# A change to a kernel

A Trainium2 kernel in Tile for eight cores. Each change is traced through the code before it is run; then its result is given, and at the end why.

## The inputs

From the reference program:

~~~python
kernel_name = 'mk_flamingo_gated_d1_seqx_r4_896e5e'
~~~

The reference program's inputs, by name, type and shape, before any split over the cores:

~~~text
x: bfloat16 [32, 256, 256]
ctx_1024: bfloat16 [32, 256, 256]
g_xattn: bfloat16 [1]
g_ffn: bfloat16 [1]
L0_xattn_Wq: bfloat16 [256, 256]
L0_xattn_bq: bfloat16 [256]
L0_xattn_Wk: bfloat16 [256, 256]
L0_xattn_bk: bfloat16 [256]
L0_xattn_Wv: bfloat16 [256, 256]
L0_xattn_bv: bfloat16 [256]
L0_xattn_Wo: bfloat16 [256, 256]
L0_xattn_bo: bfloat16 [256]
L0_ffn_w_gate: bfloat16 [768, 256]
L0_ffn_w_up: bfloat16 [768, 256]
L0_ffn_w_down: bfloat16 [256, 768]
~~~

## The kernel

This version passes the check below.

~~~python
import numpy as np
import ml_dtypes
import concourse.bass as bass
from concourse import mybir
from concourse.kernels.custom_comms.operand import get_peer_info
from concourse.libnrt import PhysicalAddress, logical_to_physical_core_id
F32 = mybir.dt.float32
BF = mybir.dt.bfloat16
I16 = mybir.dt.int16
U16 = mybir.dt.uint16
I8 = mybir.dt.int8
ALU = mybir.AluOpType
ACTF = mybir.ActivationFunctionType
AX = mybir.AxisListType
G8 = [list(range(8))]
W = 178
QMAX = 32767.0
def input_shard_spec():
    c = ("core_a", "core_b", "hbm")
    return {"x": (c, None, None), "ctx_1024": (c, None, None), "L0_ffn_w_gate": (c, None), "L0_ffn_w_up": (c, None), "L0_ffn_w_down": (None, c)}
def _consts():
    bf = ml_dtypes.bfloat16
    p = np.arange(128)
    ident = np.eye(128)
    perm = np.zeros((128, 128))
    perm[p, p ^ 8] = 1.0
    inv = 1.0 / 10000.0 ** (np.arange(0, 16, 2) / 16.0)
    f = np.arange(256)[:, None] * inv[None, :]
    emb = np.concatenate([f, f], -1)
    cos, sin = np.cos(emb).T, np.sin(emb).T
    sin = sin * np.where(np.arange(16) < 8, -1.0, 1.0)[:, None]
    cos, sin = np.tile(cos, (8, 1)), np.tile(sin, (8, 1))
    j = np.arange(W)
    m0 = (np.abs(p[:, None] - j[None]) <= 50)
    m1 = (np.abs(p[:, None] + 50 - j[None]) <= 50)
    mneg = np.where(np.concatenate([m0, m1], 1), 0.0, -240000.0)
    ones = np.zeros((128, 2, 32))
    ones[:, 0, :16] = 1
    ones[:, 1, 16:] = 1
    big = np.concatenate([ident, perm, cos, sin, mneg, ones.reshape(128, 64)], 1).astype(bf)
    me = ((p // 16) % 2 == 0)
    f32 = np.concatenate([ident, np.stack([me, ~me], 1)], 1).astype(np.float32)
    return np.ascontiguousarray(big), np.ascontiguousarray(f32)
def kernel(tc, ins, outs):
    nc = tc.nc
    V, S, P, T = nc.vector, nc.scalar, nc.gpsimd, nc.tensor
    out = outs[0]
    pid = nc.sync.partition_id()
    big_np, f32_np = _consts()
    cb_d = nc.inline_tensor(big_np, name="cbig")
    cf_d = nc.inline_tensor(f32_np, name="cf32")
    NB = big_np.shape[1]
    with tc.sbuf_pool(name="c", bufs=1) as cp, tc.sbuf_pool(name="w", bufs=3) as wp, tc.psum_pool(name="ps", bufs=1) as pp:
        n = [0]
        def bigps(dt=F32, cols=1024):
            n[0] += 1
            return pp.tile([128, cols], dt, name=f"b{n[0]}", tag="big", bufs=3)
        def sps(shape, dt=F32):
            n[0] += 1
            return pp.tile(shape, dt, name=f"s{n[0]}", tag="g", bufs=2)
        table = [None, None]
        def act(o, i, f, **kw):
            r = S.activation(o, i, f, **kw)
            tc.add_manual_dep(r.ins, table[0].ins.name, mybir.DependencyInfo(mybir.DependencyClass.NoSync, mybir.DependencyReason.DATA), reason="act table")
            table[1] = r
            return r
        def load_table(name):
            r = S.preload_act_table_set(name)
            if table[1] is not None:
                tc.add_manual_dep(r.ins, table[1].ins.name, mybir.DependencyInfo(mybir.DependencyClass.NoSync, mybir.DependencyReason.DATA), reason="act table")
            table[0] = r
        g2 = cp.tile([128, 2], BF, name="g2")
        xt = cp.tile([128, 8, 256], BF, name="xt")
        ct = cp.tile([128, 8, 256], BF, name="ct", tag="L2")
        wn = cp.tile([128, 4, 2, 256], BF, name="wn")
        cb = cp.tile([128, NB], BF, name="cb")
        cf = cp.tile([128, 130], F32, name="cf")
        b6 = cp.tile([6, 128], BF, name="b6")
        bo = cp.tile([128, 256], BF, name="bo")
        wff = cp.tile([128, 704], BF, name="wff")
        def lw(i, k):
            nc.scalar.dma_start(out=wn[:, i], in_=ins["L0_xattn_" + k].rearrange("(c p) f -> p c f", p=128))
        def lx(dst, k, h):
            nc.sync.dma_start(out=dst[:, 4 * h : 4 * h + 4], in_=ins[k][2 * h : 2 * h + 2].rearrange("b (h p) f -> p (b h) f", p=128))
        nc.sync.dma_start(out=cb[:], in_=cb_d[:, :])
        lw(0, "Wk")
        lx(ct, "ctx_1024", 0)
        lx(xt, "x", 0)
        lw(1, "Wq")
        for i, k in enumerate(("bk", "bq", "bv")):
            nc.gpsimd.dma_start(out=b6[2 * i : 2 * i + 2, :], in_=ins["L0_xattn_" + k].rearrange("(c p) -> c p", p=128))
        lw(2, "Wv")
        nc.sync.dma_start(out=cf[:], in_=cf_d[:, :])
        lx(ct, "ctx_1024", 1)
        lx(xt, "x", 1)
        lw(3, "Wo")
        load_table("natural_log_exp_and_others")
        vp = cp.tile([128, 8, 8, 2, 32], BF, name="vp", tag="L1")
        V.memset(vp[:], 0.0)
        V.memset(wff[96:128, 0:512], 0.0)
        for i, k in enumerate(("g_xattn", "g_ffn")):
            nc.gpsimd.dma_start(out=g2[:, i : i + 1], in_=ins[k][:].partition_broadcast(128))
        nc.gpsimd.dma_start(out=bo[:], in_=ins["L0_xattn_bo"][:].partition_broadcast(128))
        for i, k in enumerate(("w_gate", "w_up")):
            nc.gpsimd.dma_start(out=wff[0:96, i * 256 : i * 256 + 256], in_=ins["L0_ffn_" + k][:, :])
        nc.gpsimd.dma_start(out=wff[:, 512:704].rearrange("p (c f) -> p c f", f=96), in_=ins["L0_ffn_w_down"].rearrange("(c p) f -> p c f", p=128))
        ident, perm = cb[:, 0:128], cb[:, 128:256]
        tab = cb[:, 256:768].rearrange("p (v f) -> p v f", v=2)
        mneg = cb[:, 768 : 768 + 2 * W]
        ones2 = cb[:, 768 + 2 * W : 768 + 2 * W + 64].rearrange("p (a b) -> p a b", a=2)
        identf, me = cf[:, 0:128], cf[:, 128:130]
        onesf = cp.tile([1, 128], F32, name="onesf")
        V.memset(onesf[:], 1.0)
        wT = cp.tile([128, 4, 2, 2, 256], BF, name="wT")
        def wtrans(i, eng):
            nv = 2 if i < 2 else 1
            ps = sps([128, nv * 512], BF)
            for v in range(nv):
                for kc in range(2):
                    for oc in range(2):
                        o = v * 512 + kc * 256 + oc * 128
                        T.transpose(ps[:, o : o + 128], wn[:, i, oc, kc * 128 : kc * 128 + 128], perm if v else ident)
            eng(wT[:, i, 0:nv].rearrange("p v k f -> p (v k f)"), ps[:])
        cT = cp.tile([128, 2, 1024], BF, name="cT", tag="L4")
        xT = cp.tile([128, 2, 1024], BF, name="xT")
        def trans_half(src, dst, h, eng):
            ps = sps([128, 2, 512], BF)
            for kc in range(2):
                for t in range(4):
                    T.transpose(ps[:, kc, t * 128 : t * 128 + 128], src[:, 4 * h + t, kc * 128 : kc * 128 + 128], ident)
            eng(dst[:, :, h * 512 : h * 512 + 512], ps[:])
        def layernorm(src, dst, t0, nt):
            n[0] += 1
            st = cp.tile([128, nt, 6], F32, name=f"st{n[0]}")
            mv = cp.tile([128, nt, 2], F32, name=f"mv{n[0]}")
            rs = cp.tile([128, nt], F32, name=f"rs{n[0]}")
            for t in range(nt):
                V.bn_stats(st[:, t], src[:, t0 + t])
                V.bn_aggr(mv[:, t], st[:, t])
            V.tensor_scalar_add(rs[:], mv[:, :, 1], 1e-5)
            act(rs[:], rs[:], ACTF.Ln)
            act(rs[:], rs[:], ACTF.Exp, scale=-0.5)
            for t in range(nt):
                V.tensor_scalar(out=dst[:, t0 + t], in0=src[:, t0 + t], scalar1=mv[:, t, 0:1], scalar2=rs[:, t : t + 1], op0=ALU.subtract, op1=ALU.mult)
        xn = cp.tile([128, 8, 256], BF, name="xn", tag="L3")
        wtrans(0, S.copy)
        trans_half(ct, cT, 0, S.copy)
        layernorm(xt, xn, 0, 4)
        wtrans(1, V.tensor_copy)
        bps = sps([128, 6], BF)
        T.transpose(bps[:], b6[:], ident[0:6, 0:6])
        bcol = cp.tile([128, 6], BF, name="bcol")
        V.tensor_copy(bcol[:], bps[:])
        bps2 = sps([128, 8])
        T.matmul(bps2[:, 0:4], lhsT=ident, rhs=bcol[:, 0:4], start=True, stop=True)
        T.matmul(bps2[:, 4:8], lhsT=perm, rhs=bcol[:, 0:4], start=True, stop=True)
        bias = cp.tile([128, 2, 4], F32, name="bias")
        V.tensor_copy(bias[:].rearrange("p a b -> p (a b)"), bps2[:])
        kT = cp.tile([128, 2, 1024], BF, name="kT")
        kE = cp.tile([128, 2, 2, 1024], BF, name="kE", tag="L6")
        qT = cp.tile([128, 2, 1024], BF, name="qT")
        def qk(i, h, blk, on_act):
            src, dst = ((cT, kT), (xT, qT))[i]
            hs = slice(h * 512, h * 512 + 512)
            ps = bigps()
            for v in range(2):
                for kc in range(2):
                    T.matmul(ps[:, v * 512 : v * 512 + 512], lhsT=wT[:, i, v, kc, blk * 128 : blk * 128 + 128], rhs=src[:, kc, hs], start=kc == 0, stop=kc == 1)
            t = wp.tile([128, 2, 2, 256], BF, name="t", bufs=3)
            if on_act:
                kb = wp.tile([128, 2, 2, 256], BF, name="kb", bufs=3)
                for v in range(2):
                    act(kb[:, v], ps[:, v * 512 : v * 512 + 512].rearrange("p (a b) -> p a b", a=2), ACTF.Identity, bias=bias[:, v, i * 2 + blk : i * 2 + blk + 1])
                V.tensor_tensor(out=t[:], in0=kb[:], in1=tab.unsqueeze(2).to_broadcast([128, 2, 2, 256]), op=ALU.mult)
            else:
                for v in range(2):
                    V.scalar_tensor_tensor(out=t[:, v], in0=ps[:, v * 512 : v * 512 + 512].rearrange("p (a b) -> p a b", a=2), scalar=bias[:, v, i * 2 + blk : i * 2 + blk + 1], in1=tab[:, v].unsqueeze(1).to_broadcast([128, 2, 256]), op0=ALU.add, op1=ALU.mult)
            d = dst[:, blk, hs]
            V.tensor_add(d.rearrange("p (a b) -> p a b", a=2), t[:, 0], t[:, 1])
            if i == 0:
                for par in range(2):
                    V.tensor_scalar(out=kE[:, par, blk, hs], in0=d, scalar1=me[:, par : par + 1], scalar2=None, op0=ALU.mult)
        def vproj(t0):
            ps = sps([128, 2, 256])
            for t in range(2):
                for kc in range(2):
                    T.matmul(ps[:, t], lhsT=cT[:, kc, (t0 + t) * 128 : (t0 + t) * 128 + 128], rhs=wT[:, 2, 0, kc], start=kc == 0, stop=kc == 1)
            p5 = ps[:].rearrange("p t (a b d) -> p t a b d", b=2, d=16)
            for par in range(2):
                V.tensor_copy(vp[:, t0 : t0 + 2, :, par, par * 16 : par * 16 + 16], p5[:, :, :, par])
        oT = cp.tile([128, 2, 1024], BF, name="oT")
        pex = {}
        def scores(b, blk):
            for par in range(2):
                tiles = [bigps(), bigps()]
                for rg in range(4):
                    o = (rg % 2) * 512
                    T.matmul(tiles[rg // 2][:, o : o + 2 * W], lhsT=ident, rhs=mneg, start=True, stop=False, skip_group_check=True)
                for kt in range(2):
                    for rg in range(4):
                        o = (rg % 2) * 512 + kt * W
                        T.matmul(
                            tiles[rg // 2][:, o : o + W],
                            lhsT=kE[32 * rg : 32 * rg + 32, par, blk, b * 256 + kt * 128 : b * 256 + kt * 128 + 128],
                            rhs=qT[32 * rg : 32 * rg + 32, blk, b * 256 + kt * 78 : b * 256 + kt * 78 + W],
                            start=False, stop=kt == 1, skip_group_check=True,
                        )
                for rp in range(2):
                    e = wp.tile([128, 2, 2 * W], BF, name="e", bufs=10)
                    act(e[:], tiles[rp][:].rearrange("p (a b) -> p a b", a=2)[:, :, 0 : 2 * W], ACTF.Exp, scale=0.25)
                    pex[b, blk, par, rp] = e
        def pvs(b, blk):
            pv = sps([128, 512])
            for par in range(2):
                for kt in range(2):
                    for vd in range(2):
                        for rg in range(4):
                            T.matmul(
                                pv[32 * rg : 32 * rg + 32, vd * 256 + kt * 78 : vd * 256 + kt * 78 + W],
                                lhsT=ones2[:, par] if vd else vp[:, b * 2 + kt, blk * 4 + rg, par],
                                rhs=pex[b, blk, par, rg // 2][:, rg % 2, kt * W : kt * W + W],
                                start=(par == 0 and kt == 0 and vd == 0),
                                stop=(par == 1 and kt == 1 and vd == 1),
                                skip_group_check=True,
                                tile_position=(0, 32 * rg),
                            )
            ln = wp.tile([128, 256], F32, name="ln")
            act(ln[:], pv[:, 256:512], ACTF.Ln)
            act(ln[:], ln[:], ACTF.Exp, scale=-1.0)
            V.tensor_tensor(out=oT[:, blk, b * 256 : b * 256 + 256], in0=pv[:, 0:256], in1=ln[:], op=ALU.mult)
        xb = cp.tile([128, 8, 256], F32, name="xb")
        tbo = cp.tile([128, 256], F32, name="tbo")
        th = cp.tile([128, 2], F32, name="th")
        x1 = cp.tile([128, 8, 256], F32, name="x1")
        xn2 = cp.tile([128, 8, 256], BF, name="xn2")
        xnT = cp.tile([128, 2, 1024], BF, name="xnT")
        st1 = cp.tile([128, 4], F32, name="st1")
        def oproj(b):
            t = 2 * b
            ps = sps([128, 2, 256])
            for u in range(2):
                for blk in range(2):
                    T.matmul(ps[:, u], lhsT=oT[:, blk, (t + u) * 128 : (t + u) * 128 + 128], rhs=wT[:, 3, 0, blk], start=blk == 0, stop=blk == 1)
            V.scalar_tensor_tensor(out=x1[:, t : t + 2], in0=ps[:], scalar=th[:, 0:1], in1=xb[:, t : t + 2], op0=ALU.mult, op1=ALU.add)
            layernorm(x1, xn2, t, 2)
        def xtrans(b):
            t = 2 * b
            V.tensor_reduce(out=st1[:, b : b + 1], in_=xn2[:, t : t + 2].rearrange("p a b -> p (a b)"), axis=AX.X, op=ALU.max, apply_absolute_value=True)
            ps = sps([128, 2, 256], BF)
            for kc in range(2):
                for u in range(2):
                    T.transpose(ps[:, kc, u * 128 : u * 128 + 128], xn2[:, t + u, kc * 128 : kc * 128 + 128], ident)
            S.copy(xnT[:, :, b * 256 : b * 256 + 256], ps[:])
        qk(0, 0, 0, True)
        trans_half(xn, xT, 0, V.tensor_copy)
        qk(1, 0, 0, True)
        wtrans(2, S.copy)
        scores(0, 0)
        qk(0, 0, 1, True)
        qk(1, 0, 1, True)
        vproj(0)
        scores(0, 1)
        e2 = cp.tile([128, 2], F32, name="e2")
        V.tensor_scalar(out=e2[:], in0=g2[:], scalar1=2.0, scalar2=60.0, op0=ALU.mult, op1=ALU.min)
        act(e2[:], e2[:], ACTF.Exp)
        V.tensor_scalar_add(e2[:], e2[:], 1.0)
        V.reciprocal(e2[:], e2[:])
        V.tensor_scalar(out=th[:], in0=e2[:], scalar1=-2.0, scalar2=1.0, op0=ALU.mult, op1=ALU.add)
        pvs(0, 0)
        wtrans(3, V.tensor_copy)
        ps = sps([128, 256])
        for kc in range(2):
            T.matmul(ps[:], lhsT=bcol[:, 4 + kc : 5 + kc].to_broadcast([128, 128]), rhs=wT[:, 3, 0, kc], start=kc == 0, stop=kc == 1)
        V.tensor_tensor(out=tbo[:], in0=ps[:], in1=bo[:], op=ALU.add)
        V.tensor_scalar(out=tbo[:], in0=tbo[:], scalar1=th[:, 0:1], scalar2=None, op0=ALU.mult)
        P.tensor_tensor(out=xb[:], in0=xt[:], in1=tbo[:].unsqueeze(1).to_broadcast([128, 8, 256]), op=ALU.add)
        layernorm(xt, xn, 4, 4)
        trans_half(ct, cT, 1, V.tensor_copy)
        trans_half(xn, xT, 1, V.tensor_copy)
        vproj(2)
        scores(1, 0)
        pvs(0, 1)
        qk(0, 1, 0, False)
        qk(1, 1, 0, False)
        oproj(0)
        scores(1, 1)
        pvs(1, 0)
        xtrans(0)
        sblk = cp.tile([128, 22], F32, name="sblk")
        sinv = cp.tile([128, 22], F32, name="sinv")
        wq8 = cp.tile([128, 22, 32], I8, name="wq8")
        wdq = cp.tile([128, 704], BF, name="wdq")
        w3 = wff[:].rearrange("p (b k) -> p b k", k=32)
        V.tensor_reduce(out=sblk[:], in_=w3, axis=AX.X, op=ALU.max, apply_absolute_value=True)
        V.tensor_scalar(out=sblk[:], in0=sblk[:], scalar1=1.0 / 7.0, scalar2=1e-12, op0=ALU.mult, op1=ALU.max)
        V.reciprocal(sinv[:], sblk[:])
        V.tensor_tensor(out=wq8[:], in0=w3, in1=sinv[:].unsqueeze(2).to_broadcast([128, 22, 32]), op=ALU.mult)
        V.tensor_tensor(out=wdq[:].rearrange("p (b k) -> p b k", k=32), in0=wq8[:], in1=sblk[:].unsqueeze(2).to_broadcast([128, 22, 32]), op=ALU.mult)
        sgu_w = cp.tile([128, 4, 96], BF, name="sgu_w")
        sd_w = cp.tile([16, 1536], BF, name="sd_w")
        wgu = cp.tile([128, 4, 8, 96], BF, name="wgu")
        wdT = cp.tile([128, 6, 256], BF, name="wdT")
        ps = sps([128, 4, 96], BF)
        for i in range(4):
            T.transpose(ps[:, i], wdq[0:96, i * 128 : i * 128 + 128], ident[0:96, 0:96])
        V.tensor_copy(sgu_w[:], ps[:])
        for hf in range(2):
            ps = sps([16, 768], BF)
            for c in range(3):
                for oc in range(2):
                    o = 512 + oc * 96
                    T.transpose(ps[:, c * 256 + oc * 128 : c * 256 + oc * 128 + 128], wdq[:, o : o + 96].rearrange("p (j c) -> p c j", c=6)[:, 3 * hf + c], ident)
            V.tensor_copy(sd_w[:, hf * 768 : hf * 768 + 768], ps[:])
        wd2 = wdT[:].rearrange("p c f -> p (c f)")
        with tc.collective(replica_groups=G8, shared_outs=[wgu[:], wd2], sems=2) as cc:
            r1, r2 = cc.sems
            i1 = cc.remote_dma_broadcast_einops(wgu[:], sgu_w[:], remote_sem=r1, repeat="R p a f -> S p a R f")
            i2 = cc.remote_dma_broadcast_einops(wd2, sd_w[:], remote_sem=r2, repeat="R j f -> S (R j) f")
            cc.wait_inc(r1, i1, acquire=[wgu[:]])
            cc.wait_inc(r2, i2, acquire=[wd2])
        qk(0, 1, 1, False)
        qk(1, 1, 1, False)
        vproj(4)
        scores(2, 0)
        pvs(1, 1)
        oproj(1)
        scores(2, 1)
        pvs(2, 0)
        xtrans(1)
        vproj(6)
        scores(3, 0)
        pvs(2, 1)
        oproj(2)
        scores(3, 1)
        pvs(3, 0)
        xtrans(2)
        pvs(3, 1)
        oproj(3)
        load_table("exp_and_others")
        xtrans(3)
        def gmax(loc, k):
            nm = f"gm{n[0]}"
            n[0] += 1
            ev = cp.tile([128, 8, k], F32, name=nm + "e")
            lm = cp.tile([128, k], F32, name=nm + "l")
            with tc.collective(replica_groups=G8, shared_outs=[ev[:]], sems=1) as cc:
                (recv,) = cc.sems
                inc = cc.remote_dma_broadcast_einops(ev[:], loc[:], remote_sem=recv, repeat="R p f -> S p R f")
                cc.wait_inc(recv, inc, acquire=[ev[:]])
            V.tensor_reduce(out=lm[:], in_=ev[:].rearrange("p r k -> p k r"), axis=AX.X, op=ALU.max)
            row = cp.tile([1, k], F32, name=nm + "r")
            ps = sps([1, k, 128])
            for i in range(k):
                T.transpose(ps[:, i], lm[:, i : i + 1], identf)
            V.tensor_reduce(out=row[:], in_=ps[:], axis=AX.X, op=ALU.max)
            ps2 = sps([128, k])
            T.matmul(ps2[:], lhsT=onesf[:], rhs=row[:], start=True, stop=True)
            return ps2
        sc = lambda nm: cp.tile([128, 1], F32, name=nm)
        def ts(o, i, s1, s2, op0, op1):
            V.tensor_scalar(out=o[:], in0=i, scalar1=s1, scalar2=s2, op0=op0, op1=op1)
        def absmax(src, acc):
            ab = wp.tile([128, 1024], BF, name="ab", bufs=2)
            V.tensor_scalar(out=ab[:].bitcast(U16), in0=src.bitcast(U16), scalar1=0x7FFF, scalar2=None, op0=ALU.bitwise_and)
            V.tensor_scalar(out=ab[:], in0=ab[:], scalar1=1.0, scalar2=None, op0=ALU.mult, op1=ALU.max, accum_out=acc)
        def redmax(st, nm):
            l = sc(nm)
            V.tensor_reduce(out=l[:], in_=st, axis=AX.X, op=ALU.max)
            return l
        gx = gmax(redmax(st1[:], "l1"), 1)
        sx, isx = sc("sx"), sc("isx")
        ts(sx, gx[:], 1.0 / QMAX, 1e-12, ALU.mult, ALU.max)
        V.reciprocal(isx[:], sx[:])
        xi = cp.tile([128, 2, 1024], I16, name="xi", tag="L2")
        xq = cp.tile([128, 2, 1024], BF, name="xq", tag="L4")
        for h in range(2):
            hs = slice(h * 512, h * 512 + 512)
            V.tensor_scalar(out=xi[:, :, hs], in0=xnT[:, :, hs], scalar1=isx[:], scalar2=None, op0=ALU.mult)
            V.tensor_copy(xq[:, :, hs], xi[:, :, hs])
        gb = cp.tile([128, 2, 6, 1024], BF, name="gb", tag="L5")
        gq = gb[:, 0].bitcast(I16)
        uq = gb[:, 1].bitcast(I16)
        stm = [cp.tile([128, 6], F32, name=f"stm{i}") for i in range(4)]
        def project(i, c):
            ps = bigps()
            for kc in range(2):
                for h in range(2):
                    T.matmul(ps[:, h * 512 : h * 512 + 512], lhsT=wgu[:, i * 2 + kc].rearrange("p r f -> p (r f)").rearrange("p (m c) -> p c m", c=6)[:, c], rhs=xq[:, kc, h * 512 : h * 512 + 512], start=kc == 0, stop=kc == 1)
            S.copy(gb[:, i, c], ps[:])
        def scales(g, nm):
            s, inv, c = sc(nm + "s"), sc(nm + "i"), sc(nm + "c")
            ts(s, g[:], sx[:], 1.0 / QMAX, ALU.mult, ALU.mult)
            ts(s, s[:], 1e-12, None, ALU.max, ALU.bypass)
            V.reciprocal(inv[:], s[:])
            ts(c, inv[:], sx[:], None, ALU.mult, ALU.bypass)
            return s, c
        for c in range(6):
            project(0, c)
            absmax(gb[:, 0, c], stm[0][:, c : c + 1])
        gg = gmax(redmax(stm[0][:], "l2"), 1)
        for c in range(3):
            project(1, c)
            absmax(gb[:, 1, c], stm[1][:, c : c + 1])
        sg, cg = scales(gg, "g")
        hsg, fh = sc("hsg"), sc("fh")
        ts(hsg, sg[:], 0.5, None, ALU.mult, ALU.bypass)
        ts(fh, sg[:], 1.0 / 65536.0, None, ALU.mult, ALU.bypass)
        hb = cp.tile([128, 6, 1024], BF, name="hb", tag="L6")
        for c in range(6):
            V.tensor_scalar(out=gq[:, c], in0=gb[:, 0, c], scalar1=cg[:], scalar2=None, op0=ALU.mult)
            tt = wp.tile([128, 1024], F32, name="tt")
            act(tt[:], gq[:, c], ACTF.Tanh, scale=hsg[:])
            sq = wp.tile([128, 1024], U16, name="sq", bufs=2)
            P.tensor_scalar(out=sq[:], in0=tt[:], scalar1=32768.0, scalar2=32768.0, op0=ALU.mult, op1=ALU.add)
            V.tensor_tensor(out=hb[:, c], in0=gq[:, c], in1=sq[:], op=ALU.mult)
            absmax(hb[:, c], stm[2][:, c : c + 1])
            if c % 2 == 1:
                project(1, 3 + c // 2)
        gh = gmax(redmax(stm[2][:], "l3"), 1)
        for c in range(3, 6):
            absmax(gb[:, 1, c], stm[1][:, c : c + 1])
        gu = gmax(redmax(stm[1][:], "l4"), 1)
        sh, ish, ch = sc("sh"), sc("ish"), sc("ch")
        ts(sh, gh[:], fh[:], 1.0 / QMAX, ALU.mult, ALU.mult)
        ts(sh, sh[:], 1e-12, None, ALU.max, ALU.bypass)
        V.reciprocal(ish[:], sh[:])
        V.tensor_tensor(out=ch[:], in0=fh[:], in1=ish[:], op=ALU.mult)
        hq = hb[:].bitcast(I16)
        for c in range(6):
            V.tensor_scalar(out=hq[:, c], in0=hb[:, c], scalar1=ch[:], scalar2=None, op0=ALU.mult)
        su, cu = scales(gu, "u")
        pb = hb
        for c in range(6):
            if c % 2:
                P.tensor_scalar(out=uq[:, c], in0=gb[:, 1, c], scalar1=cu[:], scalar2=1.0, op0=ALU.mult, op1=ALU.mult)
            else:
                act(uq[:, c], gb[:, 1, c], ACTF.Identity, scale=cu[:])
        for c in range(6):
            V.tensor_tensor(out=pb[:, c], in0=hq[:, c], in1=uq[:, c], op=ALU.mult)
            absmax(pb[:, c], stm[3][:, c : c + 1])
        gp = gmax(redmax(stm[3][:], "l5"), 1)
        fp, so, iso, co, to = sc("fp"), sc("so"), sc("iso"), sc("co"), sc("to")
        V.tensor_tensor(out=fp[:], in0=sh[:], in1=su[:], op=ALU.mult)
        ts(so, gp[:], fp[:], 1.0 / QMAX, ALU.mult, ALU.mult)
        ts(so, so[:], 1e-12, None, ALU.max, ALU.bypass)
        V.reciprocal(iso[:], so[:])
        V.tensor_tensor(out=co[:], in0=fp[:], in1=iso[:], op=ALU.mult)
        V.tensor_tensor(out=to[:], in0=so[:], in1=th[:, 1:2], op=ALU.mult)
        oi = hb[:].bitcast(I16)
        oq = cp.tile([128, 6, 1024], BF, name="oq", tag="L1")
        res = cp.tile([128, 8, 256], BF, name="res", tag="L3")
        every = cp.tile([128, 4, 8, 2, 256], BF, name="every", tag="L5")
        for t in range(4):
            hs = slice(t * 256, t * 256 + 256)
            V.tensor_scalar(out=oi[:, :, hs], in0=pb[:, :, hs], scalar1=co[:], scalar2=None, op0=ALU.mult)
            V.tensor_copy(oq[:, 0:3, hs], oi[:, 0:3, hs])
            S.copy(oq[:, 3:6, hs], oi[:, 3:6, hs])
            ps = sps([128, 2, 256])
            for u in range(2):
                for c in range(6):
                    T.matmul(ps[:, u], lhsT=oq[:, c, (2 * t + u) * 128 : (2 * t + u) * 128 + 128], rhs=wdT[:, c], start=c == 0, stop=c == 5)
            V.scalar_tensor_tensor(out=res[:, 2 * t : 2 * t + 2], in0=ps[:], scalar=to[:], in1=x1[:, 2 * t : 2 * t + 2], op0=ALU.mult, op1=ALU.add)
        with tc.collective(replica_groups=G8, shared_outs=[every[:]], sems=4) as cc:
            for arm in tc.SwitchCoreId([mybir.EngineType.Pool], n=256):
                rank = arm.logical % 8
                phys = [PhysicalAddress.from_phys(logical_to_physical_core_id(arm.logical - rank + r, arm.node_id_4), node_id=arm.node_id_4) for r in range(8)]
                if rank:
                    info = get_peer_info(phys[rank], phys[0])
                    for t in range(4):
                        cc.remote_dma(every[:, t, rank], res[:, 2 * t : 2 * t + 2], remote_sem=cc.sems[t], pid=info.peer_pid, routing_id=info.peer_routing_id, dma_engine_mask=info.peer_dma_mask)
                else:
                    cc.wait_entry_barrier(synchronizes=[every[:]])
                    total = sum(get_peer_info(phys[r], phys[0]).peer_dma_mask.bit_count() for r in range(1, 8))
                    for t in range(4):
                        cc.wait_inc(cc.sems[t], total, acquire=[every[:, t]])
        with tc.If(pid == 0):
            for t in range(4):
                nc.sync.dma_start(out=out[t].rearrange("(h p) f -> p h f", p=128), in_=res[:, 2 * t : 2 * t + 2])
                for r in range(1, 8):
                    nc.sync.dma_start(out=out[r * 4 + t].rearrange("(h p) f -> p h f", p=128), in_=every[:, t, r])
~~~

## The check

Each version is built for the chip and then run in the instruction-level simulator with its race detector on. The run must end, and the outputs must be finite and agree with the reference within bounds. A version can fail by a data race, a semaphore race, a deadlock, NaN or inf, wrong values, a read of memory that it has not written, or a refusal by the build. The simulator fills memory that was never written with NaN and refuses most reads of bytes that still belong to an earlier tile. Tile gives a tile its slot at its first write; tiles of one tag take their slots in the order in which the code first writes them, while other ready work may be reordered; a deadlock over slots is found when the kernel is built. The race detector takes semaphore waits and drains, with what follows from them, as order. Queue order serves between TensorE's matmuls and transposes, except in the row-tile case below; on another engine it does not order a compute instruction's write after an earlier compute instruction's read, whatever the distance. It also counts as data races, when nothing orders them, two engines on one PSUM bank and 32-partition quadrant, reads included; two matmuls from different row tiles of one tiling mode into one bank and quadrant; and two Pool instructions in which different Q7 cores both read or both write the same 16 partitions, the cores being counted from each operand's start partition. A wait on an engine's compute instruction covers its earlier compute instructions. Most reads of SBUF or PSUM bytes last written under another tensor's name are refused, padding included.

## Change 1, to the kernel above

~~~diff
--- before.py
+++ after.py
@@ -394,48 +394,74 @@
             V.reciprocal(inv[:], s[:])
             ts(c, inv[:], sx[:], None, ALU.mult, ALU.bypass)
             return s, c
+        st2 = cp.tile([128, 2], F32, name="st2")
+        def signed(src, acc, op):
+            ab = wp.tile([128, 1024], BF, name="ab", bufs=2)
+            V.tensor_scalar(out=ab[:], in0=src, scalar1=1.0, scalar2=None, op0=ALU.mult, op1=op, accum_out=acc)
+        def ha_scale(g, c_src):
+            ts(sh, g[:], fh[:], 1.0 / QMAX, ALU.mult, ALU.mult)
+            ts(sh, sh[:], 1e-12, None, ALU.max, ALU.bypass)
+            V.reciprocal(ish[:], sh[:])
+            V.tensor_tensor(out=ch[:], in0=fh[:], in1=ish[:], op=ALU.mult)
         for c in range(6):
             project(0, c)
-            absmax(gb[:, 0, c], stm[0][:, c : c + 1])
-        gg = gmax(redmax(stm[0][:], "l2"), 1)
-        for c in range(3):
-            project(1, c)
-            absmax(gb[:, 1, c], stm[1][:, c : c + 1])
-        sg, cg = scales(gg, "g")
+            signed(gb[:, 0, c], stm[0][:, c : c + 1], ALU.max)
+            signed(gb[:, 0, c], stm[2][:, c : c + 1], ALU.min)
+        V.tensor_reduce(out=st2[:, 0:1], in_=stm[0][:], axis=AX.X, op=ALU.max)
+        V.tensor_reduce(out=st2[:, 1:2], in_=stm[2][:], axis=AX.X, op=ALU.min)
+        ts(st2[:, 1:2], st2[:, 1:2], -1.0, None, ALU.mult, ALU.bypass)
+        gg = gmax(st2, 2)
+        gm2, gmx = cp.tile([128, 2], F32, name="gm2"), sc("gmx")
+        V.tensor_copy(gm2[:], gg[:])
+        V.tensor_tensor(out=gmx[:], in0=gm2[:, 0:1], in1=gm2[:, 1:2], op=ALU.max)
+        sg, cg = scales(gmx, "g")
         hsg, fh = sc("hsg"), sc("fh")
         ts(hsg, sg[:], 0.5, None, ALU.mult, ALU.bypass)
         ts(fh, sg[:], 1.0 / 65536.0, None, ALU.mult, ALU.bypass)
+        qp, tp, sp_, hp, df = cp.tile([128, 1], I16, name="qp"), sc("tp"), cp.tile([128, 1], U16, name="sp_"), sc("hp"), sc("df")
+        ts(qp, gm2[:, 0:1], cg[:], None, ALU.mult, ALU.bypass)
+        act(tp[:], qp[:], ACTF.Tanh, scale=hsg[:])
+        ts(sp_, tp[:], 32768.0, 32768.0, ALU.mult, ALU.add)
+        V.tensor_tensor(out=hp[:], in0=qp[:], in1=sp_[:], op=ALU.mult)
+        sh, ish, ch, hm = sc("sh"), sc("ish"), sc("ch"), sc("hm")
+        V.tensor_copy(hm[:], hp[:])
+        ts(df, sg[:], 0.25, 0.279, ALU.mult, ALU.add)
+        flag = cp.tile([1, 1], mybir.dt.int32, name="flag")
+        dd = sc("dd")
+        ts(dd, hp[:], fh[:], df[:], ALU.mult, ALU.subtract)
+        V.tensor_scalar(out=flag[:], in0=dd[0:1, :], scalar1=0.0, scalar2=None, op0=ALU.is_lt)
         hb = cp.tile([128, 6, 1024], BF, name="hb", tag="L6")
+        def sigmoid_q(c, nm):
+            tt = wp.tile([128, 1024], F32, name="tt", bufs=2)
+            act(tt[:], gq[:, c], ACTF.Tanh, scale=hsg[:])
+            sq = wp.tile([128, 1024], U16, name="sq" + nm, bufs=2)
+            P.tensor_scalar(out=sq[:], in0=tt[:], scalar1=32768.0, scalar2=32768.0, op0=ALU.mult, op1=ALU.add)
+            return sq
+        for c in range(6):
+            project(1, c)
+            absmax(gb[:, 1, c], stm[1][:, c : c + 1])
         for c in range(6):
             V.tensor_scalar(out=gq[:, c], in0=gb[:, 0, c], scalar1=cg[:], scalar2=None, op0=ALU.mult)
-            tt = wp.tile([128, 1024], F32, name="tt")
-            act(tt[:], gq[:, c], ACTF.Tanh, scale=hsg[:])
-            sq = wp.tile([128, 1024], U16, name="sq", bufs=2)
-            P.tensor_scalar(out=sq[:], in0=tt[:], scalar1=32768.0, scalar2=32768.0, op0=ALU.mult, op1=ALU.add)
-            V.tensor_tensor(out=hb[:, c], in0=gq[:, c], in1=sq[:], op=ALU.mult)
-            absmax(hb[:, c], stm[2][:, c : c + 1])
-            if c % 2 == 1:
-                project(1, 3 + c // 2)
-        gh = gmax(redmax(stm[2][:], "l3"), 1)
-        for c in range(3, 6):
-            absmax(gb[:, 1, c], stm[1][:, c : c + 1])
+        pre = {c: sigmoid_q(c, "p") for c in range(2)}
         gu = gmax(redmax(stm[1][:], "l4"), 1)
-        sh, ish, ch = sc("sh"), sc("ish"), sc("ch")
-        ts(sh, gh[:], fh[:], 1.0 / QMAX, ALU.mult, ALU.mult)
-        ts(sh, sh[:], 1e-12, None, ALU.max, ALU.bypass)
-        V.reciprocal(ish[:], sh[:])
-        V.tensor_tensor(out=ch[:], in0=fh[:], in1=ish[:], op=ALU.mult)
+        su, cu = scales(gu, "u")
+        fv = nc.values_load(flag[0:1, 0:1], min_val=0, max_val=1)
+        with tc.If(fv > 0):
+            for c in range(6):
+                sq = sigmoid_q(c, "f")
+                V.tensor_tensor(out=hb[:, c], in0=gq[:, c], in1=sq[:], op=ALU.mult)
+                absmax(hb[:, c], stm[2][:, c : c + 1])
+            ghf = gmax(redmax(stm[2][:], "l3"), 1)
+            V.tensor_copy(hm[:], ghf[:])
+        ha_scale(hm, None)
+        pb = hb
         hq = hb[:].bitcast(I16)
         for c in range(6):
-            V.tensor_scalar(out=hq[:, c], in0=hb[:, c], scalar1=ch[:], scalar2=None, op0=ALU.mult)
-        su, cu = scales(gu, "u")
-        pb = hb
-        for c in range(6):
-            if c % 2:
-                P.tensor_scalar(out=uq[:, c], in0=gb[:, 1, c], scalar1=cu[:], scalar2=1.0, op0=ALU.mult, op1=ALU.mult)
-            else:
-                act(uq[:, c], gb[:, 1, c], ACTF.Identity, scale=cu[:])
-        for c in range(6):
+            sq = pre[c] if c in pre else sigmoid_q(c, "m")
+            gc = wp.tile([128, 1024], BF, name="gc", bufs=2)
+            act(gc[:], gq[:, c], ACTF.Identity, scale=ch[:])
+            P.tensor_scalar(out=uq[:, c], in0=gb[:, 1, c], scalar1=cu[:], scalar2=1.0, op0=ALU.mult, op1=ALU.mult)
+            V.tensor_tensor(out=hq[:, c], in0=gc[:], in1=sq[:], op=ALU.mult)
             V.tensor_tensor(out=pb[:, c], in0=hq[:, c], in1=uq[:, c], op=ALU.mult)
             absmax(pb[:, c], stm[3][:, c : c + 1])
         gp = gmax(redmax(stm[3][:], "l5"), 1)
~~~

### Trace

1. The hunks in order.
 - Helpers: `st2` [128,2] F32, `signed` (tag `ab`), `ha_scale`.
 - Gate maxima: `absmax` becomes one max into `stm[0]` and one min into `stm[2]`; `gmax` runs with k=2; `gm2` and `gmx` are new.
 - Scalar prediction of the peak: `qp`, `tp`, `sp_`, `hp`, `hm`, `df`, `dd`, `flag` (int32 [1,1]).
 - `sigmoid_q`: `tt` goes from 3 to 2 buffers; tags `sqp`, `sqf`, `sqm` replace `sq`. All six `project(1, c)` now stand ahead of the gate loop.
 - `pre` holds two `sqp` tiles; `values_load` and `tc.If(fv > 0)` hold the exact h maximum and its collective.
 - Main loop: `gc` tag, `hq = gc*sq`, all `uq` on Pool; `hb` keeps tag `L6`.

2. Closures. `ha_scale` uses `sh`, `ish`, `ch`, `fh`. All four are assigned in `kernel` before `ha_scale(hm, None)` runs. `gmax(st2, 2)` uses `loc[:]`, and `redmax` returns a tile, so both forms work. `ts(st2[:, 1:2], ...)` slices an AP again with `o[:]`, which is plain indexing. Closed.

3. k=2 shapes. `ev` is [128,8,2], reduced as `p k r` into `lm` [128,2]. Two transposes each write `ps[:, i]` (1x128) of [1,2,128] F32, 1024 bytes, within one 2 KiB bank. `row` is [1,2] and the matmul gives [128,2]. `V.tensor_copy(gm2[:], gg[:])` takes it out of PSUM, and the max then has two SBUF inputs both starting at partition 0. The Trainium skill allows VectorE only one PSUM tensor input; none of the new instructions has two. Closed.

4. First writers of the scalars. `st2` columns 0 and 1 come from the two reduces, and column 1 is then negated. `gmx` feeds `scales`; `sg`, `cg` feed `hsg`, `fh`, `qp`. `tp` is written by Tanh, then `sp_`, `hp`, `hm`. `df` and `fh` are two pointer scalars of one dtype in `dd`, as the engine requires. `flag` comes from `dd[0:1]`. All writes precede reads and Tile draws the semaphores. Closed.

5. Is the predicted maximum right? silu rises for positive input and its negative side stays above about -0.2785. With silu(gmax) at least 0.279 + 0.25*sg, the maximum of |h| is the value at the most positive g. `hp*fh` is that value in real units, and `flag` is 1 when it is too small. `gm2` is a maximum over all eight cores, so every core computes the same flag. Closed as algebra.

6. Reuse of `stm[2]`: minima are written first and reduced to `st2`, then the If body overwrites it with `absmax`. Both are tracked accesses on VectorE. `hm` is written before the If and again inside, so it is defined on both paths.

7. `hb` and tag `L6`. The predecessor is `kE`, whose last readers are the score matmuls. The first write of `hb` in code order is inside the If. If the branch is skipped, does anything read unwritten bytes? The main loop does `V.tensor_tensor(out=hq[:, c], in0=gc[:], in1=sq[:])` and then reads `hq[:, c]`. `hq` is a bitcast of `hb`, so the name is the same and the full 1024 columns are written first. Closed for the data; that the slot is taken inside an If and outlives it is builder behaviour no line shows.

8. Slots by hand. `pre` makes `sqp` tiles 0 and 1 in two buffers; they are read at c=0 and c=1 of the main loop, and nothing else wants that tag. `tt` is read by Pool straight after the Tanh, so two buffers rotate. `sqf` lives only in the If; `sqm` starts at c=2 and is consumed each trip, through c=5. `gc` rotates in two. `ab` is written and reduced by one instruction. No cycle.

9. Space, with 32-byte padding.
 - Eleven 4096-byte tiles or tags make 45056; `cb` 2400, `cf` 544, `b6` 256, `bo` 512, `wff` 1408 bring 50176.
 - L1 12288, `onesf` 512, `wT` 8192, L6 12288, `xb` 8192, `tbo` 1024, `x1` 8192 bring 100864.
 - `wq8` 704, `wdq` 1408, `sgu_w` 768, `sd_w` 3072, `wgu` 6144, `wdT` 3072 bring 116032; L5 (`every`) 32768 brings 148800.
 - Small tiles: 1216 up to `sinv`, and 1696 for the quantisation part. Pool `c` is 151712.
 - Pool `w`: `t` 6144, `kb` 6144, `e` 14400, `ln` 3072, `ab` 4096, `tt` 8192, three `sq` tags 12288, `gc` 4096: 58432.
 - Total 210144. The Trainium skill gives about 208 KiB usable. It fits by about 2,700 bytes; the cut of `tt` to two buffers (4096 bytes) is what makes it fit.

10. The main loop's engines. `act(gc, gq, Identity, scale=ch)` reads I16 and writes BF in SBUF. Pool converts `uq[:, c]` in place from `gb[:, 1, c]` after all its `absmax` reads and after `gu`, through `cu`. VectorE multiplies `hq` by `uq` into `pb`, element over element. These are cross-engine dependences that Tile tracks. Pool touches no PSUM. Closed.

11. Numbers. Formerly `hb` was rounded to bf16 before its maximum was taken, so `hb*ch` met 32767 exactly. Now `gc` is rounded after `hp` fixed the scale. At the peak gc = `qp`*ch = 32767/sp, about 0.5 to 1; bf16 rounding moves it by up to about 0.4%. Can `hq` pass 32767? By up to about 130 counts, yes. Clamping would cost at most 0.4% at the peak, like the bf16 rounding already present; wrapping would break that element. The Trainium skill does not say which. This stays open as a risk of wrong values.

12. Activation tables: Identity and Tanh follow `load_table("exp_and_others")`, and Tanh is in that set per the Trainium skill. No table load follows, so the record left by the If body in `table[1]` orders nothing later.

13. The collective in the If. All cores agree on `flag`, so the remote increments of `ev` come from all eight or from none, and `cc.wait_inc(recv, inc)` sits in the same branch. A mismatch between cores is excluded by step 5. Could a later `gmax(..., "l5")` count on the skipped increments? Each `tc.collective` of a `gmax` takes its own `cc.sems`, and waits by the `inc` of its own broadcast. Nothing printed makes one wait include another's count. How the entry signals of a conditional collective are placed is left out.

14. Weighing. Data flow, shapes, slots and space close. The open places are the conditional collective (a hang or refusal only through unseen builder behaviour) and the peak overflow of step 11. The riskiest new access is the read of `hq`/`hb` after a skipped branch, closed by the `out=hq[:, c]` write that precedes it. The forecast is a pass with moderate confidence.

Verdict before the run: it passes the check (chance of passing: 52 in 100).

### Result

The version passed the check.

## Why change 1 passed

A near version deadlocked:

~~~text
concourse.bass_interp.DeadlockException: Deadlock detected!
Tile sq_1376 (needed by I-1373, BassTileConditionalBlock from kernel.py::449) is waiting for a slot of tag 'sq' (without tag= or offset=, a tile's tag is its name) of pool 'w' (bufs=3); only 2 of that tag's slots are held (by sq_1331, sq_1335), but this control-flow block can't start until as many are free as its body uses.
If the tiles on a line above must be live at the same time, raise bufs= for their tag or give some of them another tag.
Core 0, ins I-1438, InstTensorScalarPtr from kernel.py::361 deadlocked waiting for instruction I-1437, InstTensorCopy from kernel.py::455 to complete in instruction I-1438
[cut]
~~~

From that version to this one:

~~~diff
--- before.py
+++ after.py
@@ -433,7 +433,7 @@
         hb = cp.tile([128, 6, 1024], BF, name="hb", tag="L6")
         def sigmoid_q(c, nm):
-            tt = wp.tile([128, 1024], F32, name="tt")
+            tt = wp.tile([128, 1024], F32, name="tt", bufs=2)
             act(tt[:], gq[:, c], ACTF.Tanh, scale=hsg[:])
-            sq = wp.tile([128, 1024], U16, name="sq", bufs=3)
+            sq = wp.tile([128, 1024], U16, name="sq" + nm, bufs=2)
             P.tensor_scalar(out=sq[:], in0=tt[:], scalar1=32768.0, scalar2=32768.0, op0=ALU.mult, op1=ALU.add)
             return sq
~~~

The riskiest place is the slots held across `with tc.If(fv > 0):`. `pre = {c: sigmoid_q(c, "p") for c in range(2)}` fills two `sq` tiles before the block, and their readers, `V.tensor_tensor(out=hq[:, c], in0=gc[:], in1=sq[:])` at c=0 and c=1, come after it. The block calls `sigmoid_q` six more times.

The deciding rule comes from the message: a control-flow block "can't start until as many are free as its body uses". In the near version all these tiles shared tag `sq` with `bufs=3`. `sq_1331` and `sq_1335`, likely the two `pre` tiles, held two slots and left one, fewer than the body uses. Their release needs the main loop, whose `hq` needs `ch`, which needs `hm`, which the block may rewrite. The report that I-1438 waits for I-1437 fits that chain: likely the `ts` of `ha_scale` behind the copy into `hm`.

Here `name="sq" + nm, bufs=2` gives `sqp`, `sqf` and `sqm`. Of these three the block draws only on `sqf`, which nothing holds on entry; `sqp` stays full without blocking it. The extra tags cost 6144 bytes and `tt` with `bufs=2` returns 4096. By the trace's total, three `tt` buffers would need 214240 bytes against about 212,800 (not run).

On a chip. No chip run of this version is shown, and a pass in the simulator leaves that open.

The trace in hindsight. The forecast was right. Step 8 decided it: `sqp` is wanted by nothing else and `sqf` "lives only in the If". It did not state the rule that a block needs its slots free on entry, and step 14 ranked `hb` as the riskiest access instead.

Step 8 is false in "`ab` is written and reduced by one instruction": that holds for `signed`, but `absmax` uses two, the `bitwise_and` and then the reducing `tensor_scalar`.

The byte totals of step 9 recount correctly. The doubt of step 7, a slot of `L6` first taken inside the block, did not stop the build. The overflow that step 11 feared, if it occurs on these inputs at all, did not take the outputs out of bounds. Steps 7 and 13 left builder behaviour open; which branch ran is not printed.

To carry over. When tiles made before a `tc.If` are read after it, check that the block's body does not draw on the same tag, or that as many slots as the body uses are free when the block starts. Add up the bytes again if tags are split to get there.
